# A change to a kernel

A Trainium2 kernel in raw Bass. Each change is traced through the code before it is run; then its result is given, and at the end why.

## The inputs

From the reference program:

~~~python
kernel_name = 'mk_conv_attn_hybrid_d2_conv_nhwc512_r2_f02397'
~~~

The reference program's inputs, by name, type and shape:

~~~text
x: float32 [8, 56, 56, 256]
L0_conv_W_u: float32 [512, 256]
L0_conv_b_u: float32 [512]
L0_conv_W_v: float32 [512, 256]
L0_conv_b_v: float32 [512]
L0_conv_W_o: float32 [256, 512]
L0_conv_b_o: float32 [256]
L0_conv_rpe_in_w: float32 [256, 2]
L0_conv_rpe_in_b: float32 [256]
L0_conv_rpe_h_w: float32 [3, 256, 256]
L0_conv_rpe_h_b: float32 [3, 256]
L0_conv_rpe_out_w: float32 [512, 256]
L0_conv_rpe_out_b: float32 [512]
L1_attn_W_qkv: float32 [768, 256]
L1_attn_W_proj: float32 [256, 256]
L1_attn_b_proj: float32 [256]
L1_ffn_fc1_w: float32 [1024, 256]
L1_ffn_fc1_b: float32 [1024]
L1_ffn_fc2_w: float32 [128, 1024]
L1_ffn_fc2_b: float32 [128]
~~~

## The kernel

This version passes the check below. Parts that the changes do not touch are left out, as marked.

~~~python
from contextlib import ExitStack
import numpy as np
import concourse.bass as bass
from concourse import mybir
F32 = mybir.dt.float32
F32R = mybir.dt.float32r
ACT = mybir.ActivationFunctionType
ALU = mybir.AluOpType
AX = mybir.AxisListType
BATCH, SIDE, CH = 8, 56, 256
TOKENS = SIDE * SIDE
WIDE = 512
# ... lines 13 to 17 left out
HALVES = CH // 128
CHUNK_ROWS = 8
CHUNK = CHUNK_ROWS * SIDE
CHUNKS = TOKENS // CHUNK
TILE = 2 * SIDE
TILES = CHUNK // TILE
# ... lines 24 to 86 left out
        last = nc.tensor.matmul(out, weights[a], data[b], start=start and i == 0, stop=stop and i == len(passes) - 1)
    return last
class Tools:
# ... lines 90 to 93 left out
    def __exit__(self, kind, *a):
        if kind is None:
# ... lines 96 to 105 left out
def kernel_rows_phase(nc, d):
    with Tools(nc, "kr") as T:
# ... lines 108 to 126 left out
        consts_in, squared, rectified, rooted, eps_added, inverted, normed = (
            T.sem(n) for n in ("consts_in", "squared", "rectified", "rooted", "eps_added", "inverted", "normed"))
# ... lines 129 to 136 left out
        with nc.Block() as block:
            @block.sync
            def _(sp):
                for tile, name in loads:
                    sp.dma_start(tile[:], d[name]).then_inc(consts_in, 16)
                with sp.Fori(0, STEPS) as s:
# ... lines 143 to 149 left out
            def _(pe):
                pe.wait_ge(consts_in, 16 * len(loads))
                with pe.Fori(0, STEPS) as s:
# ... lines 153 to 199 left out
            def _(act):
                act.wait_ge(consts_in, 16 * len(loads))
                with act.Fori(0, STEPS) as s:
# ... lines 203 to 216 left out
                    for m in range(TAIL):
# ... lines 218 to 221 left out
                        nc.scalar.activation(rows_out[u][:, r, :], row_ps[m % 2][:ROWS, :], ACT.Copy).then_inc(row_out, 1)
            @block.vector
            def _(dve):
                dve.wait_ge(consts_in, 16 * len(loads))
                with dve.Fori(0, STEPS) as s:
# ... lines 227 to 251 left out
def columns_phase(nc, d):
    with Tools(nc, "co") as T:
# ... lines 254 to 257 left out
        v_in = T.sb("v_in", [2 * SIDE, BATCH, WIDE])
        y_out = T.sb("y_out", [2 * SIDE, BATCH, WIDE])
# ... lines 260 to 266 left out
        names = ("consts_in", "taps_loaded", "taps_mm", "spec_ready", "fwd_mm", "multiplied", "combined", "inv_mm", "y_ready")
        consts_in, taps_loaded, taps_mm, spec_ready, fwd_mm, multiplied, combined, inv_mm, y_ready = (T.sem(n) for n in names)
        PAIRS = BATCH // 2
# ... lines 270 to 273 left out
        def load_taps(eng, k):
            for part in range(2):
                eng.dma_start(taps_in[:, part, :], d["kern_rows"][k + FREQ * part, 0:TAPS, :]).then_inc(taps_loaded, 16)
        def load_v(eng, k, pair):
            for part in range(2):
                eng.dma_start(v_in[part * SIDE:(part + 1) * SIDE, 2 * pair:2 * pair + 2, :],
                              d["v_rows"][k + FREQ * part, 2 * pair:2 * pair + 2, :, :].rearrange("b i c -> i b c")
                              ).then_inc(v_loaded[pair], 16)
        def store_y(eng, k, pair):
            for part in range(2):
                eng.dma_start(d["y_rows"][k + FREQ * part, 2 * pair:2 * pair + 2, :, :].rearrange("b i c -> i b c"),
                              y_out[part * SIDE:(part + 1) * SIDE, 2 * pair:2 * pair + 2, :]).then_inc(y_stored[pair], 16)
        with nc.Block() as block:
            @block.sync
            def _(sp):
                for tile, name in loads:
                    sp.dma_start(tile[:], d[name]).then_inc(consts_in, 16)
# ... lines 291 to 293 left out
                def step(k, more):
                    if more:
                        sp.wait_ge(taps_mm, k + 1)
                        load_taps(sp, k + 1)
                    for pair in range(PAIRS):
                        if more:
                            sp.wait_ge(fwd_mm, k * BATCH + 2 * pair + 2)
                            load_v(sp, k + 1, pair)
                        sp.wait_ge(y_ready, k * BATCH + 2 * pair + 2)
                        store_y(sp, k, pair)
                with sp.Fori(0, FREQ // 2) as s:
# ... lines 305 to 310 left out
            def _(pe):
                pe.wait_ge(consts_in, 16 * len(loads))
# ... lines 313 to 321 left out
                def inverse(k, b):
                    n = k * BATCH + b
# ... lines 324 to 326 left out
                    else:
                        pe.wait_ge(y_ready, k * BATCH)
# ... lines 329 to 331 left out
                def step(k, more):
                    for b in range(BATCH):
                        if b == BATCH // 2 and more:
# ... lines 335 to 337 left out
                        pe.wait_ge(multiplied, k * BATCH + max(b - 1, 0))
# ... lines 339 to 344 left out
                    for b in range(BATCH - LAG, BATCH):
                        inverse(k, b)
                spectrum(0)
                with pe.Fori(0, FREQ // 2) as s:
# ... lines 349 to 352 left out
            def _(act):
                def spectrum(k, i):
                    act.wait_ge(taps_mm, k + 1)
                    for col, part in ((0, 0), (1, 1), (2, 0)):
                        last = nc.scalar.activation(spec[i][:, bass.ts(col, WIDE)], taps_ps[:POINTS, bass.ts(part, WIDE)], ACT.Copy)
                    last.then_inc(spec_ready, 1)
                def step(k, i, more):
                    for b in range(BATCH):
                        if b == BATCH // 2 and more:
                            spectrum(k + 1, 1 - i)
                        act.wait_ge(inv_mm, k * BATCH + b + 1)
                        if b % 2 == 0:
                            act.wait_ge(y_stored[b // 2], k * 32)
                        nc.scalar.activation(y_out[:, b, :], y_ps[b % 2][:2 * SIDE, :], ACT.Copy).then_inc(y_ready, 1)
                spectrum(0, 0)
                with act.Fori(0, FREQ // 2) as s:
# ... lines 369 to 372 left out
            def _(dve):
                def step(k, i):
                    dve.wait_ge(spec_ready, k + 1)
                    for b in range(BATCH):
                        dve.wait_ge(fwd_mm, k * BATCH + b + 1)
                        dve.wait_ge(combined, k * BATCH + max(b - 1, 0))
# ... lines 379 to 381 left out
                with dve.Fori(0, FREQ // 2) as s:
# ... lines 383 to 386 left out
            def _(pool):
                def step(k):
                    for b in range(BATCH):
                        pool.wait_ge(multiplied, k * BATCH + b + 1)
                        pool.wait_ge(inv_mm, k * BATCH + max(b - 1, 0))
                        nc.gpsimd.tensor_tensor(prod[b % 2][:, :WIDE], direct[b % 2][:, :WIDE], direct[b % 2][:, WIDE:], ALU.subtract)
                        nc.gpsimd.tensor_tensor(prod[b % 2][:, WIDE:], cross[b % 2][:, :WIDE], cross[b % 2][:, WIDE:],
                                                ALU.add).then_inc(combined, 1)
                with pool.Fori(0, FREQ // 2) as s:
# ... lines 396 to 398 left out
def stats_phase(nc, d):
    with Tools(nc, "st") as T:
# ... lines 401 to 409 left out
        consts_in, transposed, measured, chain, group_mm, rooted, row_mm, rows_made, rows_stored = (
            T.sem(n) for n in ("consts_in", "transposed", "measured", "chain", "group_mm", "rooted", "row_mm",
# ... lines 412 to 415 left out
        with nc.Block() as block:
            @block.sync
            def _(sp):
                sp.dma_start(ident[:], d["ident"]).then_inc(consts_in, 16)
                sp.dma_start(group_mean[:], d["group_mean"]).then_inc(consts_in, 16)
                for j in range(CHUNKS):
                    sp.dma_start(x_in[j][:], d["x_tiles"][j]).then_inc(x_loaded[j], 16)
                with sp.Fori(1, BATCH) as b:
# ... lines 424 to 427 left out
            def _(pe):
                pe.wait_ge(consts_in, 32)
                with pe.Fori(0, BATCH) as b:
# ... lines 431 to 451 left out
            def _(act):
                with act.Fori(0, BATCH) as b:
# ... lines 454 to 458 left out
                act.wait_ge(rows_stored, 16 * BATCH * CHUNKS)
            @block.vector
            def _(dve):
                with dve.Fori(0, BATCH) as b:
# ... lines 463 to 473 left out
                    nc.vector.tensor_tensor(off[:], moments[:, :, 0], group[:, :, 0], ALU.subtract).then_inc(chain, 1)
# ... lines 475 to 489 left out
def project_phase(nc, d):
    with Tools(nc, "pr") as T:
# ... lines 492 to 508 left out
        (consts_in, scaled, gx_ready, squared, rooted, eps_added, inverted, xn_ready, xt_mm, xt0_ready, xt1_ready, v_mm, biased,
         v_ready, row_mm, row0_out, row1_out) = (T.sem(n) for n in (
             "consts_in", "scaled", "gx_ready", "squared", "rooted", "eps_added", "inverted", "xn_ready", "xt_mm", "xt0_ready",
             "xt1_ready", "v_mm", "biased", "v_ready", "row_mm", "row0_out", "row1_out"))
# ... lines 513 to 515 left out
        ALL = BATCH * CHUNKS
# ... lines 517 to 519 left out
        def all_steps(eng, front, step):
            front(0, 0)
            with eng.Fori(0, ALL // 2 - 1) as s:
# ... lines 523 to 526 left out
        with nc.Block() as block:
            @block.sync
            def _(sp):
                for tile, name in loads:
                    sp.dma_start(tile[:], d[name]).then_inc(consts_in, 16)
                with sp.Fori(0, ALL // 2) as s:
# ... lines 533 to 539 left out
            def _(pool):
                with pool.Fori(0, ALL // 2) as s:
# ... lines 542 to 553 left out
            def _(pe):
                pe.wait_ge(consts_in, 16 * len(loads))
# ... lines 556 to 565 left out
                def step(s, u, after):
                    g = 2 * s + u
                    def row_pass(t):
                        pe.wait_ge(v_ready, g * TILES + t + 1)
# ... lines 570 to 589 left out
            def _(act):
                act.wait_ge(consts_in, 16 * len(loads))
# ... lines 592 to 600 left out
                def scale_rows(s, u):
# ... lines 602 to 604 left out
                    for t in range(TILES):
                        last = nc.scalar.activation(xn[u][:, t, :], gx[u][:, t, :], ACT.Copy, scale=inv[u][:, t:t + 1])
                    last.then_inc(xn_ready, 1)
                def take_xt(s, u):
# ... lines 609 to 612 left out
                    nc.scalar.activation(xn_t[u][:, 0, :], xt_ps[0][:, :CHUNK], ACT.Copy).then_inc(xt0_ready, 1)
# ... lines 614 to 617 left out
                def step(s, u, after):
                    g = 2 * s + u
                    def take_row(t):
# ... lines 621 to 623 left out
                        nc.scalar.activation(rows_out[u][:, 2 * t, :], row_ps[t % 2][0][:ROWS, :], ACT.Copy).then_inc(row0_out, 1)
                    for t in range(TILES):
                        act.wait_ge(biased, g * TILES + t + 1)
                        act.wait_ge(row_mm, g * TILES + max(t - 1, 0))
                        nc.scalar.activation(v[t % 2][:], v_pre[t % 2][:], ACT.Silu).then_inc(v_ready, 1)
# ... lines 629 to 639 left out
            def _(dve):
                dve.wait_ge(consts_in, 16 * len(loads))
# ... lines 642 to 666 left out
                def step(s, u, after):
# ... lines 668 to 673 left out
                    for t in range(TILES):
                        dve.wait_ge(v_mm, g * TILES + t + 1)
                        dve.wait_ge(v_ready, g * TILES + max(t - 1, 0))
# ... lines 677 to 687 left out
def mix_phase(nc, d):
    with Tools(nc, "mx") as T:
# ... lines 690 to 709 left out
        n1_t = [T.sb(f"n1_t{u}", [128, HALVES, CHUNK]) for u in range(2)]
        BLOCKS = WIDE // 128
# ... lines 712 to 714 left out
        (consts_in, row_prep, scaled_x, resid_ready, u_mm, gate_ready, y_mm, mixed_ready, o_mm, t1_ready, measured, aggregated,
         var_ready, rooted, inverted, shift_ready, n1_ready, nt_mm, nt0_ready, nt1_ready) = (T.sem(n) for n in (
             "consts_in", "row_prep", "scaled_x", "resid_ready", "u_mm", "gate_ready", "y_mm", "mixed_ready", "o_mm", "t1_ready",
# ... lines 718 to 722 left out
        PAIRS = BATCH * CHUNKS // 2
        loads = [(w_u, "w_u"), (u_bias, "u_bias"), (w_o, "w_o"), (o_bias, "o_bias"), (row_inv, "row_inv"), (ident, "ident")]
        def all_steps(eng, step):
# ... lines 726 to 728 left out
            with eng.Fori(1, last) as s:
# ... lines 730 to 733 left out
        with nc.Block() as block:
            @block.sync
            def _(sp):
                for tile, name in loads:
                    sp.dma_start(tile[:], d[name]).then_inc(consts_in, 16)
                with sp.Fori(0, PAIRS) as s:
# ... lines 740 to 750 left out
            def _(pool):
                pool.wait_ge(consts_in, 16 * len(loads))
                with pool.Fori(0, PAIRS) as s:
# ... lines 754 to 766 left out
            def _(pe):
                pe.wait_ge(consts_in, 16 * len(loads))
# ... lines 769 to 822 left out
            def _(act):
                act.wait_ge(consts_in, 16 * len(loads))
# ... lines 825 to 832 left out
                def take_norm(s, u):
# ... lines 834 to 836 left out
                    nc.scalar.activation(n1_t[u][:, 0, :], o_ps[0][:, :CHUNK], ACT.Copy).then_inc(nt0_ready, 1)
                def store_norm(s, u):
# ... lines 839 to 841 left out
                    act.dma_start(d["n1_t"][g], n1_t[u][:]).then_inc(nt_stored[u], 16)
# ... lines 843 to 866 left out
            def _(dve):
# ... lines 868 to 875 left out
                def take_norm(s, u):
# ... lines 877 to 879 left out
                    nc.vector.tensor_copy(n1_t[u][:, 1, :], o_ps[1][:, :CHUNK]).then_inc(nt1_ready, 1)
# ... lines 881 to 923 left out
def attention_phase(nc, d):
    with Tools(nc, "at") as T:
        NT = CHUNKS * TILES
        HB = 128 // HEAD
        BLOCKS = 4
# ... lines 929 to 932 left out
        w_qkv = [T.sb(f"w_qkv_{part}", [128, HALVES, 3 * CH], F32R) for part in ("high", "low")]
# ... lines 934 to 940 left out
        n_raw = [T.sb(f"n_raw{i}", [128, HALVES, CHUNK]) for i in range(2)]
        n_t = [[T.sb(f"n_t{i}_{part}", [128, HALVES, CHUNK], F32R) for part in ("high", "low")] for i in range(2)]
        qk_t = T.sb("qk_t", [128, BLOCKS, TOKENS])
        k = T.sb("k", [TILE, NT, CH])
        v = T.sb("v", [TILE, NT, CH])
# ... lines 946 to 948 left out
        const, const2 = T.sb("const", [COMPACT, 1]), T.sb("const2", [COMPACT, 1])
        flow, inv_flow, kept = (T.sb(n, [COMPACT, CHUNK]) for n in ("flow", "inv_flow", "kept"))
        clipped = source = flow
        factor = alloc = kept
        rows = [T.sb(f"rows_{part}", [COMPACT, CHUNK], F32R) for part in ("high", "low")]
        source_tok = T.sb("source_tok", [TILE, TILES, COMPACT])
        z_part, z_inv, z_factor = T.sb("z_part", [COMPACT, 1]), T.sb("z_inv", [128, HALVES]), T.sb("z_factor", [128, HALVES])
        kv = T.sb("kv", [128, HALVES, 128])
        fb = [T.sb(f"fb{i}", [128, CHUNK]) for i in range(2)]
        upd_t = [T.sb(f"upd_t{i}", [128, HALVES, CHUNK]) for i in range(2)]
# ... lines 959 to 972 stand in the diff
        QT, UPDS, SUMS = CHUNKS * BLOCKS, CHUNKS * HALVES, CHUNKS * TILES // 2
        PER_SLOT = [(CHUNKS + 1) // 2, CHUNKS // 2]
# ... lines 975 to 980 stand in the diff
        loads = [(w_proj, "w_proj"), (p_bias, "p_bias"), (ident, "ident"), (same_head, "same_head"),
                 (row_head, "row_head"), (z_rows, "z_rows")]
        head_mask = same_head[:, 0:128:HEAD]
        def wait_link(eng, b, name):
            eng.wait_ge(link, b * LINKS + ALL_LINKS[name])
        def window(x, j):
            at = AHEAD + x * STRIDE - j * SETS
            return sel[:, at:at + COMPACT]
        def part_free(eng, b, i):
            if i < 2:
                eng.wait_ge(kt_mm, b * NT)
            elif i < CHUNKS + 2:
# ... lines 993 to 998 stand in the diff
            def _(sp):
                for tile, name in loads:
                    sp.dma_start(tile[:], d[name]).then_inc(consts_in, 16)
                sp.dma_start(raw_w, d["w_qkv"]).then_inc(raw_in, 16)
# ... lines 1003 to 1030 stand in the diff
                        split_done(j)
                        for x in range(BLOCKS):
                            n = BLOCKS * j + x
                            if n >= 2:
                                pe.wait_ge(qt_ready, b * QT + n - 1)
                            else:
                                pe.wait_ge(qt_ready, b * QT)
                                pe.wait_ge(fb_ready, b * UPDS)
                            for h in range(HALVES):
                                last = product(nc, qt_ps[n % 2][:, :CHUNK], [w[:, h, x * 128:(x + 1) * 128] for w in w_qkv],
                                               [part[:, h, :] for part in n_t[j % 2]], start=h == 0, stop=h == HALVES - 1)
                            last.then_inc(qt_mm, 1)
                    def project(j):
                        i = CHUNKS + j
# ... lines 1045 to 1052 stand in the diff
                                               [w[:, h, CH:] for w in w_qkv], start=h == 0, stop=h == HALVES - 1)
                            last.then_inc(kt_mm, 1)
                    def head_sums(sums, out_bank, done):
                        for x in range(BLOCKS):
                            y = (x + 2) % BLOCKS
                            last = nc.tensor.matmul(out_bank[:COMPACT, CONST:CONST + 1], row_head[:, SETS - HB * (x + 1):SETS - HB * (x + 1) + COMPACT], sums[:, y:y + 1],
                                                    start=x == 0, stop=x == BLOCKS - 1)
                        last.then_inc(const_mm, 1)
                        for j in range(CHUNKS):
                            for x in range(BLOCKS):
                                last = nc.tensor.matmul(out_bank[:COMPACT, :CHUNK], window(x, j),
                                                        qk_t[:, x, j * CHUNK:(j + 1) * CHUNK],
                                                        start=j == 0 and x == 0, stop=j == CHUNKS - 1 and x == BLOCKS - 1)
                        last.then_inc(done, 1)
                    for j in range(CHUNKS):
                        project_t(j)
                    pe.wait_ge(t2_ready, b * SUMS)
                    project(0)
                    project(1)
                    wait_link(pe, b, "sel")
                    head_sums(total_eps, flow_ps, flow_mm)
                    project(2)
                    def spread_rows(out, n):
                        nc.tensor.matmul(out, spread[:, n, :], rows[0][:], start=True, stop=False)
# ... lines 1077 to 1084 stand in the diff
                    project(4)
                    project(5)
                    pe.wait_ge(source_ready, b + 1)
                    for t in range(TILES):
                        last = nc.tensor.transpose(turn_ps[:TILE, t * COMPACT:(t + 1) * COMPACT],
                                                   source[:, t * TILE:(t + 1) * TILE], ident[:COMPACT, :COMPACT])
                    last.then_inc(turn_mm, 1)
                    for h in range(HALVES):
# ... lines 1093 to 1105 stand in the diff
                            if n >= 2:
                                pe.wait_ge(fb_ready, b * UPDS + n - 1)
                            spread_rows(fb_ps[n % 2][:, :CHUNK], BLOCKS * j + h).then_inc(fb_mm, 1)
                        for h in range(HALVES):
                            n = HALVES * j + h
                            if n == 0:
                                wait_link(pe, b, "kv")
                            if n >= 2:
                                pe.wait_ge(upd_ready, b * UPDS + n - 1)
                            nc.tensor.matmul(upd_ps[n % 2][:, :CHUNK], kv[:, h, :], qk_t[:, h, j * CHUNK:(j + 1) * CHUNK],
                                             start=True, stop=True).then_inc(upd_mm, 1)
                    def output(j):
                        pe.wait_ge(upd_ready, b * UPDS + HALVES * (j + 1))
                        for pair in range(TILES // 2):
                            n = j * TILES // 2 + pair
                            if n >= 2:
                                pe.wait_ge(t2_ready, b * SUMS + n - 1)
                            for t in (2 * pair, 2 * pair + 1):
                                for h in range(HALVES):
                                    last = nc.tensor.matmul(proj_ps[n % 2][:TILE, (t % 2) * CH:(t % 2 + 1) * CH],
                                                            upd_t[j % 2][:, h, t * TILE:(t + 1) * TILE], w_proj[:, h, :],
                                                            start=h == 0, stop=h == HALVES - 1)
                            last.then_inc(proj_mm, 1)
# ... lines 1129 to 1141 stand in the diff
                nc.scalar.activation(w_qkv[0][:], raw_w, ACT.Copy).then_inc(split_consts, 1)
                for i in range(2):
# ... lines 1144 to 1177 stand in the diff
                                         ).then_inc(turned, 1)
                    take_k(6)
                    for n in range(UPDS):
                        j = n // HALVES
# ... lines 1182 to 1193 stand in the diff
            def _(dve):
                dve.wait_ge(consts_in, 16 * len(loads))
                dve.wait_ge(cleared, 1)
# ... lines 1197 to 1203 stand in the diff
                            dve.wait_ge(k_ready, b * NT + n + 1)
# ... lines 1205 to 1214 stand in the diff
                        step(name + "_low", nc.vector.tensor_tensor(rows[1][:], values[:], rows[0][:].bitcast(F32), ALU.subtract))
                    mask3 = head_mask.unsqueeze(1).to_broadcast([128, 2, HB])
                    def select(name, sums):
                        for x in (0, 2):
                            y = (x + 2) % BLOCKS
# ... lines 1220 to 1227 stand in the diff
                    step("total_eps", nc.vector.tensor_scalar(total_eps[:], total[:], ATT_EPS, None, ALU.add))
# ... lines 1229 to 1237 stand in the diff
                                                          ALU.mult, ALU.add))
                    wait_link(dve, b, "const")
                    step("flow", nc.vector.tensor_scalar(flow[:], flow_ps[:COMPACT, :CHUNK], const[:, 0:1], None, ALU.add))
                    wait_link(dve, b, "flow")
# ... lines 1242 to 1254 stand in the diff
                    step("total2", nc.vector.reduce_sum(total2[:], part2[:], axis=AX.X))
                    wait_link(dve, b, "total2")
                    step("total2_eps", nc.vector.tensor_scalar(total2_eps[:], total2[:], ATT_EPS, None, ALU.add))
# ... lines 1258 to 1264 stand in the diff
                                                           ALU.mult, ALU.add))
                    wait_link(dve, b, "const2")
# ... lines 1267 to 1288 stand in the diff
                    step("z_inv", nc.vector.reciprocal(z_inv[:], z_ps[:, :HALVES]))
# ... lines 1290 to 1297 stand in the diff
                    def take_update(j):
                        for h in range(HALVES):
                            n = HALVES * j + h
                            dve.wait_ge(upd_mm, b * UPDS + n + 1)
                            dve.wait_ge(fb_ready, b * UPDS + n + 1)
                            if j >= 2:
                                dve.wait_ge(proj_mm, b * SUMS + (j - 1) * TILES // 2)
                            nc.vector.tensor_tensor(upd_t[j % 2][:, h, :], upd_ps[n % 2][:, :CHUNK], fb[n % 2][:], ALU.mult
                                                    ).then_inc(upd_ready, 1)
                    def add_residual(j):
                        dve.wait_ge(t1_biased, b * CHUNKS + j + 1)
                        for pair in range(TILES // 2):
                            n = j * TILES // 2 + pair
                            dve.wait_ge(proj_mm, b * SUMS + n + 1)
                            nc.vector.tensor_tensor(t1[j % 2][:, 2 * pair:2 * pair + 2, :],
                                                    proj_ps[n % 2][:TILE, :].rearrange("p (t c) -> p t c", t=2),
# ... lines 1314 to 1322 stand in the diff
        PAIRS_T = CHUNK // 2
        fc1_raw = T.sb("fc1_raw", [128, HALVES, HIDDEN])
        interp = T.sb("interp", [128, HALVES, 128])
        fc1 = T.sb("fc1", [128, HIDDEN])
        fc1_bias = T.sb("fc1_bias", [128, NB])
        fc2 = T.sb("fc2", [128, NB, 128])
        fc2_bias = T.sb("fc2_bias", [128, 1])
        pair_tok = T.sb("pair_tok", [TILE, SIDE])
        pair_down = T.sb("pair_down", [128, HALVES, 128])
        pair_up = T.sb("pair_up", [128, CH])
# ... lines 1333 to 1339 left out
        low = [T.sb(f"low{u}", [128, PAIRS_T]) for u in range(2)]
# ... lines 1341 to 1343 left out
        pairs_ps, low_ps, new_ps = T.ps("pairs", [128, 512]), T.ps("low", [128, 512]), T.ps("new", [128, 512])
# ... lines 1345 to 1347 left out
        (consts_in, fc1_mm, fc1_ready, measured, aggregated, var_ready, rooted, inverted, shift_ready, n2_ready, base_ready,
         pairs_mm, pairs_ready, low_mm, low_ready, hid_mm, hid_ready, new_mm, change_ready, up_mm, out_ready) = (
            T.sem(n) for n in ("consts_in", "fc1_mm", "fc1_ready", "measured", "aggregated", "var_ready", "rooted", "inverted",
                               "shift_ready", "n2_ready", "base_ready", "pairs_mm", "pairs_ready", "low_mm", "low_ready",
# ... lines 1352 to 1354 left out
        PAIRS = BATCH * CHUNKS // 2
        loads = [(fc1_raw, "fc1"), (interp, "interp"), (fc1_bias, "fc1_bias"), (fc2, "fc2"), (fc2_bias, "fc2_bias"),
                 (pair_tok, "pair_tok"), (pair_down, "pair_down"), (pair_up, "pair_up")]
        def all_steps(eng, front, step):
            front(0, 0)
            with eng.Fori(0, PAIRS - 1) as s:
# ... lines 1361 to 1364 left out
        with nc.Block() as block:
            @block.sync
            def _(sp):
                for tile, name in loads:
                    sp.dma_start(tile[:], d[name]).then_inc(consts_in, 16)
                with sp.Fori(0, PAIRS) as s:
# ... lines 1371 to 1375 left out
            def _(pool):
                with pool.Fori(0, PAIRS) as s:
# ... lines 1378 to 1382 left out
            def _(pe):
                pe.wait_ge(consts_in, 16 * len(loads))
# ... lines 1385 to 1398 left out
                def low_band(s, u):
                    g = 2 * s + u
                    pe.wait_ge(pairs_ready, g + 1)
                    pe.wait_ge(low_ready, g)
# ... lines 1403 to 1409 left out
                def step(now, after):
# ... lines 1411 to 1419 left out
                    pe.wait_ge(low_ready, g + 1)
                    for m in range(NB):
                        pe.wait_ge(hid_ready, g * NB + max(m - FB + 1, 0))
                        nc.tensor.matmul(hid_ps[m % FB][:, :PAIRS_T], fc1[:, m * 128:(m + 1) * 128], low[u][:],
# ... lines 1424 to 1442 left out
            def _(act):
                act.wait_ge(consts_in, 16 * len(loads))
                for i in range(2):
                    act.wait_ge(fc1_mm, i + 1)
                    nc.scalar.activation(fc1[:, i * 512:(i + 1) * 512], up_ps[i][:], ACT.Copy).then_inc(fc1_ready, 1)
# ... lines 1448 to 1450 left out
                def take_pairs(s, u):
                    act.wait_ge(pairs_mm, 2 * s + u + 1)
                    act.wait_ge(low_mm, 2 * s)
                    nc.scalar.activation(pairs[u][:].rearrange("p h t -> p (h t)"), pairs_ps[:, :CHUNK], ACT.Copy
                                         ).then_inc(pairs_ready, 1)
                def take_low(s, u):
                    act.wait_ge(low_mm, 2 * s + u + 1)
                    act.wait_ge(change_ready, 2 * s)
                    nc.scalar.activation(low[u][:], low_ps[:, :PAIRS_T], ACT.Copy).then_inc(low_ready, 1)
# ... lines 1460 to 1482 left out
            def _(dve):
                dve.wait_ge(consts_in, 16 * len(loads))
# ... lines 1485 to 1514 left out
                def step(now, after):
# ... lines 1516 to 1523 left out
                    nc.vector.scalar_tensor_tensor(out=change[:].rearrange("p (t r) -> p t r", r=2),
                                                   in0=new_ps[:, :PAIRS_T].unsqueeze(2).to_broadcast(twice), scalar=fc2_bias[:, 0:1],
                                                   in1=low[u][:].unsqueeze(2).to_broadcast(twice), op0=ALU.add, op1=ALU.subtract
# ... lines 1527 to 1535 left out
def program(nc, d):
    def scratch(name, shape):
        d[name] = nc.dram_tensor(name, shape, F32, kind="Internal").ap()
    chunks = BATCH * CHUNKS
    scratch("kern_rows", (ROWS, TAPS_PAD, WIDE))
    scratch("gn_rows", (chunks, 1, 2 * CH))
    scratch("xn_t", (chunks, 128, HALVES, CHUNK))
    scratch("v_rows", (ROWS, BATCH, SIDE, WIDE))
    scratch("y_rows", (ROWS, BATCH, SIDE, WIDE))
    scratch("t1_tiles", (chunks, TILE, TILES, CH))
    scratch("n1_t", (chunks, 128, HALVES, CHUNK))
    scratch("t2_tiles", (chunks, TILE, TILES, CH))
# ... lines 1548 to 1552 left out
def kernel(**inputs):
# ... lines 1554 to 1580 left out
    d["result"] = nc.dram_tensor("result", (BATCH, SIDE, SIDE, CH), F32, kind="ExternalOutput").ap()
    program(nc, d)
    return run_bass_kernel_spmd(nc, [arrays], core_ids=[0]).results[0]["result"]
~~~

## The check

Each version is built for the chip and then run in the instruction-level simulator with its race detector on. The run must end, and the outputs must be finite and agree with the reference within bounds. A version can fail by a data race, a semaphore race, a deadlock, NaN or inf, wrong values, a read of memory that it has not written, or a refusal by the build. The simulator fills memory that was never written with NaN and refuses most reads of bytes that still belong to an earlier tile.

## Change 1, to the kernel above

~~~diff
--- before.py
+++ after.py
@@ -959,14 +959,15 @@
         scratch = fb[0]
         t1 = [T.sb(f"t1{i}", [TILE, TILES, CH]) for i in range(2)]
         bank = [T.ps(f"bank{i}", [128, 512]) for i in range(8)]
-        qt_ps, flow_ps, kept_ps, sum_ps, kt_ps = bank[0:2], bank[2], bank[3], bank[4:6], bank[6:8]
+        qt_ps, flow_ps, kept_ps, kt_ps = bank[0:2], bank[2], bank[3], bank[6:8]
+        wide_ps = bank[0:2] + bank[4:6]
         turn_ps, z_ps, kv_ps = bank[0], bank[1], bank[2:4]
         fb_ps, upd_ps, proj_ps = bank[0:2], bank[4:6], bank[6:8]
         CONST = CHUNK
-        (consts_in, cleared, raw_in, split_consts, high_ready, low_ready, qt_mm, qt_ready, kt_mm, k_ready, v_ready, const_mm, flow_mm, spread_mm, sum_ready, kept_mm, link,
+        (consts_in, cleared, raw_in, split_consts, high_ready, low_ready, qt_mm, qt_ready, kt_mm, k_ready, v_ready, v_ready_s, const_mm, flow_mm, spread_mm, sum_ready, kept_mm, link,
          alloc_ready, source_ready, turn_mm, turned, z_mm, v_scaled, kv_mm, fb_mm, fb_ready, upd_mm, upd_ready, proj_mm,
          t1_biased, t2_ready) = (T.sem(n) for n in (
-             "consts_in", "cleared", "raw_in", "split_consts", "high_ready", "low_ready", "qt_mm", "qt_ready", "kt_mm", "k_ready", "v_ready", "const_mm", "flow_mm", "spread_mm",
+             "consts_in", "cleared", "raw_in", "split_consts", "high_ready", "low_ready", "qt_mm", "qt_ready", "kt_mm", "k_ready", "v_ready", "v_ready_s", "const_mm", "flow_mm", "spread_mm",
              "sum_ready", "kept_mm", "link", "alloc_ready", "source_ready", "turn_mm", "turned", "z_mm", "v_scaled", "kv_mm",
              "fb_mm", "fb_ready", "upd_mm", "upd_ready", "proj_mm", "t1_biased", "t2_ready"))
         n_loaded, t1_loaded, t2_stored = ([T.sem(f"{n}{i}") for i in range(2)] for n in ("n_loaded", "t1_loaded", "t2_stored"))
@@ -975,6 +976,7 @@
         ALL_LINKS = {name: i + 1 for i, name in enumerate((
             "total", "total_eps", "sel", "const", "flow", "inv_flow", "inv_high", "inv_low", "total2", "total2_eps", "sel2", "const2",
             "kept", "clipped", "factor", "factor_high", "factor_low", "z_inv", "z_factor", "kv"))}
+        V_ON_SCALAR = (2, 4, 6)
         LINKS = len(ALL_LINKS)
         raw_w = qk_t[:, 0, :HALVES * 3 * CH].rearrange("p (h c) -> p h c", h=HALVES)
         raw_spread = [qk_t[:COMPACT, 1 + i, :CHUNKS * BLOCKS // 2 * 128].rearrange("p (n c) -> p n c", c=128) for i in range(2)]
@@ -993,6 +995,13 @@
                 eng.wait_ge(qt_mm, b * QT + (i - 1) * BLOCKS)
             else:
                 eng.wait_ge(kt_mm, b * NT + (i - CHUNKS - 1) * TILES)
+        def v_out(eng, b, n):
+            own = V_ON_SCALAR if n // TILES in V_ON_SCALAR else [j for j in range(CHUNKS) if j not in V_ON_SCALAR]
+            eng.wait_ge(v_ready_s if own is V_ON_SCALAR else v_ready, (b * len(own) + own.index(n // TILES)) * TILES + n % TILES + 1)
+        def over_images(eng, image):
+            with eng.Fori(0, BATCH - 1) as b:
+                image(b, True)
+            image(BATCH - 1, False)
         sel_heads = sel[:, AHEAD:].rearrange("p (x w) -> p x w", x=BLOCKS)[:, :, :HB]
         with nc.Block() as block:
             @block.sync
@@ -1003,28 +1012,36 @@
                 for i in range(2):
                     sp.dma_start(raw_spread[i], d["spread"][:, i * CHUNKS * BLOCKS // 2:(i + 1) * CHUNKS * BLOCKS // 2]
                                  ).then_inc(raw_in, 16)
-                with sp.Fori(0, BATCH) as b:
-                    for i in range(2 * CHUNKS):
-                        sp.wait_ge(high_ready, b * 2 * CHUNKS + max(i - 1, 0))
-                        sp.wait_ge(low_ready, b * 2 * CHUNKS + max(i - 1, 0))
-                        sp.dma_start(n_raw[i % 2][:], d["n1_t"][b * CHUNKS + i % CHUNKS]).then_inc(n_loaded[i % 2], 16)
+                def load(b, i):
+                    sp.wait_ge(high_ready, b * 2 * CHUNKS + max(i - 1, 0))
+                    sp.wait_ge(low_ready, b * 2 * CHUNKS + max(i - 1, 0))
+                    sp.dma_start(n_raw[i % 2][:], d["n1_t"][b * CHUNKS + i % CHUNKS]).then_inc(n_loaded[i % 2], 16)
+                load(0, 0)
+                load(0, 1)
+                def image(b, more):
+                    for i in range(2, 2 * CHUNKS):
+                        load(b, i)
+                    for i in range(2 if more else 0):
+                        load(b + 1, i)
                     for j in range(CHUNKS):
                         sp.wait_ge(t2_stored[j % 2], (b * PER_SLOT[j % 2] + j // 2) * 16)
                         sp.dma_start(t1[j % 2][:], d["t1_tiles"][b * CHUNKS + j]).then_inc(t1_loaded[j % 2], 16)
+                over_images(sp, image)
             @block.gpsimd
             def _(pool):
                 nc.gpsimd.memset(sel[:], 0.0).then_inc(cleared, 1)
                 pool.wait_ge(consts_in, 16 * len(loads))
-                with pool.Fori(0, BATCH) as b:
+                def image(b, more):
                     for j in range(CHUNKS):
                         pool.wait_ge(t1_loaded[j % 2], (b * PER_SLOT[j % 2] + j // 2 + 1) * 16)
                         nc.gpsimd.tensor_tensor(t1[j % 2][:], t1[j % 2][:], p_bias[:].unsqueeze(1).to_broadcast([TILE, TILES, CH]),
                                                 ALU.add).then_inc(t1_biased, 1)
+                over_images(pool, image)
             @block.tensor
             def _(pe):
                 pe.wait_ge(consts_in, 16 * len(loads))
                 pe.wait_ge(split_consts, 4)
-                with pe.Fori(0, BATCH) as b:
+                def image(b, more):
                     def split_done(i):
                         pe.wait_ge(low_ready, b * 2 * CHUNKS + i + 1)
                     def project_t(j):
@@ -1045,8 +1062,9 @@
                         split_done(i)
                         for n in range(j * TILES, (j + 1) * TILES):
                             t = n % TILES
-                            pe.wait_ge(k_ready, b * NT + max(n - 1, 0))
-                            pe.wait_ge(v_ready, b * NT + max(n - 1, 0))
+                            if n >= 2:
+                                pe.wait_ge(k_ready, b * NT + n - 1)
+                                v_out(pe, b, n - 2)
                             for h in range(HALVES):
                                 last = product(nc, kt_ps[n % 2][:TILE, :],
                                                [part[:, h, t * TILE:(t + 1) * TILE] for part in n_t[i % 2]],
@@ -1077,8 +1095,8 @@
                         return nc.tensor.matmul(out, spread[:, n, :], rows[1][:], start=False, stop=True)
                     wait_link(pe, b, "inv_low")
                     for n in range(QT):
-                        pe.wait_ge(sum_ready, b * QT + max(n - 1, 0))
-                        spread_rows(sum_ps[n % 2][:, :CHUNK], n).then_inc(spread_mm, 1)
+                        pe.wait_ge(sum_ready, b * QT + max(n - 3, 0))
+                        spread_rows(wide_ps[n % 4][:, :CHUNK], n).then_inc(spread_mm, 1)
                     project(3)
                     wait_link(pe, b, "sel2")
                     head_sums(total2_eps, kept_ps, kept_mm)
@@ -1093,13 +1111,13 @@
                         last = nc.tensor.matmul(z_ps[:, h:h + 1], z_rows[:, h, :], z_part[:], start=True, stop=True)
                     last.then_inc(z_mm, 1)
                     project(6)
-                    for h in range(HALVES):
-                        for n in range(NT):
-                            if h == 0 and n % TILES == 0:
-                                pe.wait_ge(v_scaled, b * CHUNKS + n // TILES + 1)
+                    for n in range(NT):
+                        if n % TILES == 0:
+                            pe.wait_ge(v_scaled, b * CHUNKS + n // TILES + 1)
+                        for h in range(HALVES):
                             last = nc.tensor.matmul(kv_ps[h][:, :128], k[:, n, h * 128:(h + 1) * 128],
                                                     v[:, n, h * 128:(h + 1) * 128], start=n == 0, stop=n == NT - 1)
-                        last.then_inc(kv_mm, 1)
+                    last.then_inc(kv_mm, 1)
                     def update(j):
                         for h in range(HALVES):
                             n = HALVES * j + h
@@ -1129,13 +1147,15 @@
                     wait_link(pe, b, "factor_low")
                     pe.wait_ge(turned, b + 1)
                     wait_link(pe, b, "z_inv")
-                    pe.wait_ge(v_ready, (b + 1) * NT)
+                    v_out(pe, b, NT - 1)
+                    v_out(pe, b, NT - TILES - 1)
                     pe.wait_ge(k_ready, (b + 1) * NT)
                     for j in range(CHUNKS):
                         update(j)
                         if j:
                             output(j - 1)
                     output(CHUNKS - 1)
+                over_images(pe, image)
             @block.scalar
             def _(act):
                 act.wait_ge(raw_in, 16 * 3)
@@ -1144,34 +1164,36 @@
                     nc.scalar.activation(spread[:, i * CHUNKS * BLOCKS // 2:(i + 1) * CHUNKS * BLOCKS // 2, :], raw_spread[i],
                                          ACT.Copy).then_inc(split_consts, 1)
                 act.wait_ge(split_consts, 4)
-                with act.Fori(0, BATCH) as b:
-                    def high_part(i):
-                        act.wait_ge(n_loaded[i % 2], (b * CHUNKS + i // 2 + 1) * 16)
-                        part_free(act, b, i)
-                        nc.scalar.activation(n_t[i % 2][0][:], n_raw[i % 2][:], ACT.Copy).then_inc(high_ready, 1)
+                def high_part(b, i):
+                    act.wait_ge(n_loaded[i % 2], (b * CHUNKS + i // 2 + 1) * 16)
+                    part_free(act, b, i)
+                    nc.scalar.activation(n_t[i % 2][0][:], n_raw[i % 2][:], ACT.Copy).then_inc(high_ready, 1)
+                high_part(0, 0)
+                high_part(0, 1)
+                def image(b, more):
                     def take_k(j):
                         for n in range(j * TILES, (j + 1) * TILES):
                             act.wait_ge(kt_mm, b * NT + n + 1)
                             nc.scalar.activation(k[:, n, :], kt_ps[n % 2][:TILE, :CH], ACT.Sigmoid).then_inc(k_ready, 1)
+                            if j in V_ON_SCALAR:
+                                nc.scalar.activation(v[:, n, :], kt_ps[n % 2][:TILE, CH:], ACT.Copy).then_inc(v_ready_s, 1)
                     act.wait_ge(upd_mm, b * UPDS)
-                    act.wait_ge(kv_mm, b * HALVES)
-                    high_part(0)
-                    high_part(1)
+                    act.wait_ge(kv_mm, b)
                     for n in range(QT):
                         j, x = divmod(n, BLOCKS)
                         act.wait_ge(qt_mm, b * QT + n + 1)
                         nc.scalar.activation(qk_t[:, x, j * CHUNK:(j + 1) * CHUNK], qt_ps[n % 2][:, :CHUNK], ACT.Sigmoid,
                                              accum_out=part[:, x, j:j + 1]).then_inc(qt_ready, 1)
                         if x == BLOCKS - 1:
-                            high_part(j + 2)
+                            high_part(b, j + 2)
                     for j in range(4):
                         take_k(j)
-                        high_part(CHUNKS + j + 2)
+                        high_part(b, CHUNKS + j + 2)
+                    take_k(4)
+                    high_part(b, CHUNKS + 6)
                     wait_link(act, b, "clipped")
                     nc.scalar.activation(alloc[:], kept[:], ACT.Sigmoid).then_inc(alloc_ready, 1)
                     nc.scalar.activation(source[:], clipped[:], ACT.Exp, accum_out=z_part[:]).then_inc(source_ready, 1)
-                    take_k(4)
-                    high_part(CHUNKS + 6)
                     take_k(5)
                     act.wait_ge(turn_mm, b + 1)
                     nc.scalar.activation(source_tok[:].rearrange("p t r -> p (t r)"), turn_ps[:TILE, :TILES * COMPACT], ACT.Copy
@@ -1182,12 +1204,15 @@
                         act.wait_ge(fb_mm, b * UPDS + n + 1)
                         act.wait_ge(upd_ready, b * UPDS + max(n - 1, 0))
                         nc.scalar.activation(fb[n % 2][:], fb_ps[n % 2][:, :CHUNK], ACT.Copy).then_inc(fb_ready, 1)
+                        if more and n % HALVES == 1 and j < 2:
+                            high_part(b + 1, j)
                         if n % HALVES == 1 and j >= 2:
                             act.wait_ge(t2_ready, b * SUMS + (j - 1) * TILES // 2)
                             act.dma_start(d["t2_tiles"][b * CHUNKS + j - 2], t1[j % 2][:]).then_inc(t2_stored[j % 2], 16)
                     for j in range(CHUNKS - 2, CHUNKS):
                         act.wait_ge(t2_ready, b * SUMS + (j + 1) * TILES // 2)
                         act.dma_start(d["t2_tiles"][b * CHUNKS + j], t1[j % 2][:]).then_inc(t2_stored[j % 2], 16)
+                over_images(act, image)
                 for i in range(2):
                     act.wait_ge(t2_stored[i], 16 * BATCH * PER_SLOT[i])
             @block.vector
@@ -1197,7 +1222,13 @@
                 dve.wait_ge(raw_in, 16 * 3)
                 dve.wait_ge(split_consts, 1)
                 nc.vector.tensor_tensor(w_qkv[1][:], raw_w, w_qkv[0][:].bitcast(F32), ALU.subtract).then_inc(split_consts, 1)
-                with dve.Fori(0, BATCH) as b:
+                def low_part(b, i):
+                    dve.wait_ge(high_ready, b * 2 * CHUNKS + i + 1)
+                    high, low = n_t[i % 2]
+                    nc.vector.tensor_tensor(low[:], n_raw[i % 2][:], high[:].bitcast(F32), ALU.subtract).then_inc(low_ready, 1)
+                low_part(0, 0)
+                low_part(0, 1)
+                def image(b, more):
                     def take_v(j):
                         for n in range(j * TILES, (j + 1) * TILES):
                             dve.wait_ge(kt_mm, b * NT + n + 1)
@@ -1205,10 +1236,6 @@
                             nc.vector.tensor_copy(v[:, n, :], kt_ps[n % 2][:TILE, CH:]).then_inc(v_ready, 1)
                     def step(name, instruction):
                         instruction.then_inc(link, 1)
-                    def low_part(i):
-                        dve.wait_ge(high_ready, b * 2 * CHUNKS + i + 1)
-                        high, low = n_t[i % 2]
-                        nc.vector.tensor_tensor(low[:], n_raw[i % 2][:], high[:].bitcast(F32), ALU.subtract).then_inc(low_ready, 1)
                     def split_rows(name, values):
                         step(name + "_high", nc.vector.tensor_copy(rows[0][:], values[:]))
                         wait_link(dve, b, name + "_high")
@@ -1220,8 +1247,8 @@
                             last = nc.vector.tensor_tensor(sel_heads[:, x:x + 2, :], mask3,
                                                            sums[:, y:y + 2].unsqueeze(2).to_broadcast([128, 2, HB]), ALU.mult)
                         step(name, last)
-                    for i in range(CHUNKS + 2):
-                        low_part(i)
+                    for i in range(2, CHUNKS + 2):
+                        low_part(b, i)
                     dve.wait_ge(qt_ready, (b + 1) * QT)
                     step("total", nc.vector.reduce_sum(total[:], part[:], axis=AX.X))
                     wait_link(dve, b, "total")
@@ -1229,9 +1256,9 @@
                     wait_link(dve, b, "total_eps")
                     select("sel", total_eps)
                     take_v(0)
-                    low_part(CHUNKS + 2)
+                    low_part(b, CHUNKS + 2)
                     take_v(1)
-                    low_part(CHUNKS + 3)
+                    low_part(b, CHUNKS + 3)
                     dve.wait_ge(const_mm, 2 * b + 1)
                     dve.wait_ge(flow_mm, b + 1)
                     step("const", nc.vector.tensor_scalar(const[:], flow_ps[:COMPACT, CONST:CONST + 1], ATT_EPS, ATT_EPS,
@@ -1242,13 +1269,12 @@
                     step("inv_flow", nc.vector.reciprocal(inv_flow[:], flow[:]))
                     wait_link(dve, b, "inv_flow")
                     split_rows("inv", inv_flow)
-                    take_v(2)
-                    low_part(CHUNKS + 4)
+                    low_part(b, CHUNKS + 4)
                     for n in range(QT):
                         j, x = divmod(n, BLOCKS)
                         dve.wait_ge(spread_mm, b * QT + n + 1)
                         dve.wait_ge(sum_ready, b * QT + n)
-                        nc.vector.scalar_tensor_tensor(out=scratch[:], in0=sum_ps[n % 2][:, :CHUNK], scalar=1.0,
+                        nc.vector.scalar_tensor_tensor(out=scratch[:], in0=wide_ps[n % 4][:, :CHUNK], scalar=1.0,
                                                        in1=qk_t[:, x, j * CHUNK:(j + 1) * CHUNK], op0=ALU.mult, op1=ALU.mult,
                                                        accum_out=part2[:, x, j:j + 1]).then_inc(sum_ready, 1)
                     dve.wait_ge(sum_ready, (b + 1) * QT)
@@ -1258,7 +1284,7 @@
                     wait_link(dve, b, "total2_eps")
                     select("sel2", total2_eps)
                     take_v(3)
-                    low_part(CHUNKS + 5)
+                    low_part(b, CHUNKS + 5)
                     dve.wait_ge(const_mm, 2 * b + 2)
                     dve.wait_ge(kept_mm, b + 1)
                     step("const2", nc.vector.tensor_scalar(const2[:], kept_ps[:COMPACT, CONST:CONST + 1], ATT_EPS, ATT_EPS,
@@ -1267,22 +1293,20 @@
                     step("kept", nc.vector.tensor_scalar(kept[:], kept_ps[:COMPACT, :CHUNK], const2[:, 0:1], None, ALU.add))
                     wait_link(dve, b, "kept")
                     step("clipped", nc.vector.tensor_scalar(clipped[:], kept[:], 1.0, -1.0, ALU.min, ALU.max))
-                    take_v(4)
-                    low_part(CHUNKS + 6)
+                    low_part(b, CHUNKS + 6)
                     take_v(5)
                     dve.wait_ge(alloc_ready, b + 1)
                     step("factor", nc.vector.tensor_tensor(factor[:], inv_flow[:], alloc[:], ALU.mult))
                     wait_link(dve, b, "factor")
                     split_rows("factor", factor)
                     def scale_v(j):
-                        dve.wait_ge(v_ready, b * NT + (j + 1) * TILES)
+                        v_out(dve, b, (j + 1) * TILES - 1)
                         for t in range(TILES):
                             heads = v[:, j * TILES + t, :].rearrange("p (h c) -> p h c", c=HEAD)
                             each = source_tok[:, t, j * SETS + 2 * HB:(j + 1) * SETS].unsqueeze(2).to_broadcast([TILE, 2 * HB, HEAD])
                             last = nc.vector.tensor_tensor(heads, heads, each, ALU.mult)
                         last.then_inc(v_scaled, 1)
                     dve.wait_ge(turned, b + 1)
-                    take_v(6)
                     for j in range(CHUNKS):
                         scale_v(j)
                     dve.wait_ge(z_mm, b + 1)
@@ -1290,8 +1314,8 @@
                     wait_link(dve, b, "z_inv")
                     step("z_factor", nc.vector.tensor_scalar(z_factor[:], z_inv[:], TOKENS / V_SCALE, None, ALU.mult))
                     wait_link(dve, b, "z_factor")
+                    dve.wait_ge(kv_mm, b + 1)
                     for h in range(HALVES):
-                        dve.wait_ge(kv_mm, b * HALVES + h + 1)
                         last = nc.vector.scalar_tensor_tensor(out=kv[:, h, :], in0=kv_ps[h][:, :128], scalar=z_factor[:, h:h + 1],
                                                               in1=same_head[:], op0=ALU.mult, op1=ALU.mult)
                     step("kv", last)
@@ -1314,9 +1338,12 @@
                                                     t1[j % 2][:, 2 * pair:2 * pair + 2, :], ALU.add).then_inc(t2_ready, 1)
                     for j in range(CHUNKS):
                         take_update(j)
+                        if more and j in (2, 3):
+                            low_part(b + 1, j - 2)
                         if j:
                             add_residual(j - 1)
                     add_residual(CHUNKS - 1)
+                over_images(dve, image)
 def ffn_phase(nc, d):
     with Tools(nc, "ff") as T:
         NB = HIDDEN // 128
~~~

### Trace

1. Hunks in diff order. (a) `sum_ps` (banks 4, 5) becomes `wide_ps = bank[0:2] + bank[4:6]`; semaphore `v_ready_s` is added. (b) `V_ON_SCALAR = (2, 4, 6)`. (c) `v_out` and `over_images` are added. (d) SP: `load(b, i)`, with parts 0 and 1 of the next image prefetched before the `t1` loads. (e) Pool: the same loop through `over_images`. (f) PE `project`: waits only for `n >= 2`, through `v_out`. (g) Spread: four banks, wait `n-3`. (h) `kv` matmuls: n outer, h inner, one `kv_mm` per image. (i) PE waits before `update`. (j) ACT: `high_part(b, i)` hoisted, `take_k` also writes `v`, `take_k(4)` and `high_part(b, 13)` move before `clipped`, and prefetch in the update loop. (k) DVE: `low_part` hoisted, `take_v(2)`, `take_v(4)`, `take_v(6)` dropped, a new `kv_mm` wait, `low_part(b+1, ...)` at j = 2, 3.

2. Constants: CHUNKS 7, TILES 4, NT 28, QT 28, UPDS 14, SUMS 14; 14 parts per image. DVE takes `v` for chunks 0, 1, 3, 5: 16 `v_ready` per image. ACT takes 2, 4, 6: 12 `v_ready_s`. `v_out` for n=27 gives (3b+2)*4+4 = 12b+12; for n=23 it gives (4b+3)*4+4 = 16b+16; for n=8 it gives 12b+1. `own is V_ON_SCALAR` holds when that tuple was picked. Each semaphore has one incrementing engine, so the counts agree.

3. Does `project` still protect `kt_ps`? At n=2: `k_ready` 28b+1 and `v_out(0)`, so bank 6 is free. At n=10, `v_out(8)` is ACT's first; at n=12, `v_out(10)`; at n=14, `v_out(12)` is DVE's 16b+9. At n=0, 1 the waits are gone, but the previous image's PE stream waited `v_out(NT-1)`, `v_out(NT-TILES-1)` and `k_ready (b+1)*NT` before `update`. The `proj_ps` reads of banks 6 and 7 are closed by `pe.wait_ge(t2_ready, b * SUMS)`. ACT and DVE in one bank: for a DVE chunk `dve.wait_ge(k_ready, b * NT + n + 1)` stays; for an ACT chunk both reads are ACT's.

4. Is `k` ordered before the `kv` matmuls now that chunk 6 has no DVE `k_ready` wait? PE's project waits cover k up to n=25. For 26 and 27 the route is `v_scaled` 7b+7, from `scale_v(6)`, from `v_ready_s` 12b+12, whose increment sits on an ACT instruction issued after the `k` activation. The Trainium skill's PSUM page gives ScalarE a strict FIFO queue, and engine-attached updates fire on completion. The columns phase also puts `spec_ready` only on the last of three ACT copies. The order holds under that FIFO.

5. WAR on `v` and `k`: ACT writes them after `act.wait_ge(kv_mm, b)`. `kv_mm` now rises once per image, on the matmul n=27, h=1; PE matmuls complete in program order (the Trainium skill, tensor engine), so both banks are covered. DVE writes `v` after its own `kv_mm` b+1 of the image before. Interleaving n and h opens two accumulation groups, but `kv_ps` is `bank[2:4]`: separate banks, so neither `start` clears the other.

6. `wide_ps`. Spread n=0 writes bank 0, last read by ACT as `qt_ps`. PE waited `inv_low`, which DVE published after `dve.wait_ge(qt_ready, (b + 1) * QT)`. n=4 needs `sum_ready` 28b+1, so the n=0 read is over; n=27 needs 28b+24, freeing n=23. Afterwards bank 0 becomes `turn_ps`: `source_ready` follows `clipped`, which follows `dve.wait_ge(sum_ready, (b + 1) * QT)`. Bank 1 as `z_ps` comes after the same wait. Banks 4 and 5 as `upd_ps` come later still, and are returned by DVE's reads before its next `inv_low`. Closed.

7. Parts and slots. `load(b+1, 0)` and `load(b+1, 1)` wait `high_ready` and `low_ready` 14(b+1): all 14 parts of image b are read, so both `n_raw` slots are free. `n_loaded[0]` for part 0 of b+1 must be (7(b+1)+1)*16; seven loads per slot per image give that. At most one load per slot is outstanding, since `load(b, i+2)` waits `high_ready` of part i. `high_part(b+1, 0)` waits `part_free`, `kt_mm` 28(b+1), so no product still reads `n_t`; `low_part` follows `high_ready`. Main loops run parts 2..8 then 9..13; with two prefetched the count is 14.

8. First and last trips: parts 0 and 1 of image 0 are issued before the loops on SP, ACT and DVE. For b=7 `more` is False on all three, so no load 56 and no extra parts. The Fori gives b=0..6, with `b + 1` at most 7. Final sums still match `16 * BATCH * PER_SLOT[i]`.

9. Could the order in the middle deadlock? DVE's `low_part(b, 11)` needs `high_part(11)`, after `take_k(2)`, with `kt_mm` 28b+12. PE does `project(2)` before waiting `inv_low`, and its frees come from `take_v(1)` and ACT: no cycle. `project(3)` follows the spread; `take_v(3)` follows `sel2`, which needs only the sums. `low_part(12)` needs `take_k(3)`. `low_part(13)` needs ACT's `take_k(4)`, now before `clipped`; `project(4)` needs `low_part(11)` and `sel2`, both earlier on DVE. Had `take_k(4)` stayed behind `clipped`, that would be fine too.

10. `project(5)` n=22 needs `take_v(5)`, behind `low_part(13)` and `k_ready` from `take_k(5)`; ACT reaches it after `clipped`, already published. Then `source_ready`, transposes, `turned`, `project(6)`. DVE's `scale_v(6)` needs `take_k(6)`, which needs only `project(6)`, freed by ACT and `take_v(5)`. `dve.wait_ge(kv_mm, b + 1)` follows all seven `scale_v`. No cycle.

11. Update loop. ACT at n=1 waits the prefetch load, which needs only parts already done; at n=3 likewise. DVE's `low_part(b+1, 0)` sits after `take_update(2)`, which needs `fb_ready` up to n=5, so ACT has passed n=3 already. ACT's store at n=5 waits `t2_ready` 14b+2, from `add_residual(0)` at j=1, before that. SP's `t1` loads come after the prefetch loads, which need `low_part(b, 13)`, long past. No cycle.

12. Early PE start in image b+1: `project_t(0)` writes banks 0 and 1 after `fb_ready` b*UPDS, and ACT writes `qk_t` only after `upd_mm` b*UPDS. Closed.

13. Operands: the new ACT copy reads PSUM and writes fp32 SBUF, which is legal; DVE's `wide_ps` read is still its single PSUM input. No buffer grows.

14. The riskiest new access is ACT writing `v` from `kt_ps`. It is closed by `act.wait_ge(kv_mm, b)` before it, and by `v_out` in `project` and `scale_v` after it. Nothing found fails; the forecast is a pass, with the remaining doubt on the FIFO ordering of step 4.

Verdict before the run: it passes the check (chance of passing: 88 in 100).

### Result

The version passed the check.

## Why change 1 passed

A near version failed with a semaphore race:

~~~text
SemaphoreRace: Activation (I-6095) increments semaphore 110:at_v_ready from 8 to 9 and is not ordered after PE (I-4532)'s wait for it >= 8, which can be met by DVE (I-6634) (incremented it to 8) and also by this update: on hardware the wait may pass after either.
~~~

From that version to this one:

~~~diff
--- before.py
+++ after.py
@@ -965,8 +965,8 @@
         fb_ps, upd_ps, proj_ps = bank[0:2], bank[4:6], bank[6:8]
         CONST = CHUNK
-        (consts_in, cleared, raw_in, split_consts, high_ready, low_ready, qt_mm, qt_ready, kt_mm, k_ready, v_ready, const_mm, flow_mm, spread_mm, sum_ready, kept_mm, link,
+        (consts_in, cleared, raw_in, split_consts, high_ready, low_ready, qt_mm, qt_ready, kt_mm, k_ready, v_ready, v_ready_s, const_mm, flow_mm, spread_mm, sum_ready, kept_mm, link,
          alloc_ready, source_ready, turn_mm, turned, z_mm, v_scaled, kv_mm, fb_mm, fb_ready, upd_mm, upd_ready, proj_mm,
          t1_biased, t2_ready) = (T.sem(n) for n in (
-             "consts_in", "cleared", "raw_in", "split_consts", "high_ready", "low_ready", "qt_mm", "qt_ready", "kt_mm", "k_ready", "v_ready", "const_mm", "flow_mm", "spread_mm",
+             "consts_in", "cleared", "raw_in", "split_consts", "high_ready", "low_ready", "qt_mm", "qt_ready", "kt_mm", "k_ready", "v_ready", "v_ready_s", "const_mm", "flow_mm", "spread_mm",
              "sum_ready", "kept_mm", "link", "alloc_ready", "source_ready", "turn_mm", "turned", "z_mm", "v_scaled", "kv_mm",
              "fb_mm", "fb_ready", "upd_mm", "upd_ready", "proj_mm", "t1_biased", "t2_ready"))
@@ -996,4 +996,7 @@
             else:
                 eng.wait_ge(kt_mm, b * NT + (i - CHUNKS - 1) * TILES)
+        def v_out(eng, b, n):
+            own = V_ON_SCALAR if n // TILES in V_ON_SCALAR else [j for j in range(CHUNKS) if j not in V_ON_SCALAR]
+            eng.wait_ge(v_ready_s if own is V_ON_SCALAR else v_ready, (b * len(own) + own.index(n // TILES)) * TILES + n % TILES + 1)
         def over_images(eng, image):
             with eng.Fori(0, BATCH - 1) as b:
@@ -1060,6 +1063,7 @@
                         for n in range(j * TILES, (j + 1) * TILES):
                             t = n % TILES
-                            pe.wait_ge(k_ready, b * NT + max(n - 1, 0))
-                            pe.wait_ge(v_ready, b * NT + max(n - 1, 0))
+                            if n >= 2:
+                                pe.wait_ge(k_ready, b * NT + n - 1)
+                                v_out(pe, b, n - 2)
                             for h in range(HALVES):
                                 last = product(nc, kt_ps[n % 2][:TILE, :],
@@ -1144,5 +1148,6 @@
                     pe.wait_ge(turned, b + 1)
                     wait_link(pe, b, "z_inv")
-                    pe.wait_ge(v_ready, (b + 1) * NT)
+                    v_out(pe, b, NT - 1)
+                    v_out(pe, b, NT - TILES - 1)
                     pe.wait_ge(k_ready, (b + 1) * NT)
                     for j in range(CHUNKS):
@@ -1172,5 +1177,5 @@
                             nc.scalar.activation(k[:, n, :], kt_ps[n % 2][:TILE, :CH], ACT.Sigmoid).then_inc(k_ready, 1)
                             if j in V_ON_SCALAR:
-                                nc.scalar.activation(v[:, n, :], kt_ps[n % 2][:TILE, CH:], ACT.Copy).then_inc(v_ready, 1)
+                                nc.scalar.activation(v[:, n, :], kt_ps[n % 2][:TILE, CH:], ACT.Copy).then_inc(v_ready_s, 1)
                     act.wait_ge(upd_mm, b * UPDS)
                     act.wait_ge(kv_mm, b)
@@ -1296,5 +1301,5 @@
                     split_rows("factor", factor)
                     def scale_v(j):
-                        dve.wait_ge(v_ready, b * NT + (j + 1) * TILES)
+                        v_out(dve, b, (j + 1) * TILES - 1)
                         for t in range(TILES):
                             heads = v[:, j * TILES + t, :].rearrange("p (h c) -> p h c", c=HEAD)
~~~

ACT now also drains `v` from `kt_ps`, so chunk 2 follows two DVE chunks. In the near version both engines raised `v_ready`. PE's old wait `b * NT + max(n - 1, 0)` asks for 8 at n=9, meaning DVE's tile 7 has left bank 7. But n=8 was released at 7, so ACT can copy tile 8 and make the count 8 while DVE still reads tile 7. The message says this: PE's wait for >= 8 can be met by DVE (I-6634) or by Activation (I-6095). The message gives only the count, but of PE's printed waits on `v_ready` in the near version only n=9 of image 0 asks for 8.

The passing version gives ACT `v_ready_s`, and `v_out(pe, b, n - 2)` at n=9 waits for `v_ready` 16b+8, which only DVE can raise. Tile 8 is counted separately as `v_ready_s` 12b+1 at n=10. `scale_v` and the waits before `update` use the same helper. In the kernel before the change, DVE alone raised `v_ready`, so its count identified a tile. The deciding rule, from the message: a wait must not be meetable by an update ordered neither after it nor after the increments it counts. That bank 7 would be overwritten on a chip follows from the code, not run.

The trace in hindsight. The forecast was right. Step 2 decided it: "Each semaphore has one incrementing engine", with 16 `v_ready` and 12 `v_ready_s` per image; steps 3 and 14 tie this to reuse of `kt_ps`. Recounted: `v_out` 12b+12 at 27, 16b+16 at 23, 16b+9 at 12; 14 parts; store wait 14b+2. Step 4 rests on an inference from the strict FIFO that the Trainium skill gives ScalarE, so `k` tiles 26 and 27 before the `kv` matmuls are passed by the simulator, not settled for a chip. The deadlock doubts of steps 9 to 11 are settled by the run for the simulator.

To carry over. When part of a drain moves to a second engine, check that a counted wait on the old semaphore still identifies one tile; if both engines raise it without an order, so that the wait can be met by either's update, give each its own semaphore, as here, and recompute every waiter's count.
